# A change to a kernel

A Trainium2 kernel in Tile for eight cores. Each change is traced through the code before it is run; then its result is given, and at the end why.

## The inputs

From the reference program:

~~~python
kernel_name = 'mk_flamingo_gated_d1_seqx_r4_7771a1'
~~~

The reference program's inputs, by name, type and shape, before any split over the cores:

~~~text
x: bfloat16 [4, 1024, 256]
ctx_1024: bfloat16 [4, 154, 256]
g_xattn: bfloat16 [1]
g_ffn: bfloat16 [1]
L0_xattn_Wq: bfloat16 [256, 256]
L0_xattn_bq: bfloat16 [256]
L0_xattn_Wk: bfloat16 [256, 256]
L0_xattn_bk: bfloat16 [256]
L0_xattn_Wv: bfloat16 [256, 256]
L0_xattn_bv: bfloat16 [256]
L0_xattn_Wo: bfloat16 [256, 256]
L0_xattn_bo: bfloat16 [256]
L0_ffn_w_fc: bfloat16 [1024, 256]
L0_ffn_b_fc: bfloat16 [1024]
L0_ffn_w_proj: bfloat16 [256, 1024]
L0_ffn_b_proj: bfloat16 [256]
~~~

## The kernel

This version passes the check below.

~~~python
import contextlib
import ml_dtypes
import numpy as np
import concourse.bass as bass
import concourse.tile as tile
from concourse import mybir
from concourse.libnrt import PhysicalAddress, get_dma_mask_from_physical, logical_to_physical_core_id
ALL = ("core_a", "core_b", "hbm")
AB = ("core_a", "core_b")
GROUPS = [list(range(8))]
BF = mybir.dt.bfloat16
F32 = mybir.dt.float32
U16 = mybir.dt.uint16
U32 = mybir.dt.uint32
AF = mybir.ActivationFunctionType
OP = mybir.AluOpType
AX = mybir.AxisListType
B, S, D, H = 4, 1024, 256, 16
NK = 154
QR = NK // 2
NM = (S - NK) // 2
M0 = 128 - QR
FF = 1024
NEG = -1e10
TINY = float(2.0 ** -126)
ORDER = """
qb0 vPe x12 qb1 W11 qk0 x13 x11 qk2 rd0 qk3 rd2 qk4 rd3 qk1 rd4 kq6_0 bn2 kq6_1 rd1 ex6_0 ag2 kq0_0 vv2 bn1
ex6_1 rs2 ag1 qk5 vv1 kq0_1 ex0_0 nm2 rs1 rd5 bn3 y2 kq12_1 ag3 ex0_1 vv3 nm1 kq12_0 xr2 rs3 ex12_1 fs0 xe2
ex12_0 xc2 nm3 xa2:POOL y1 av fe0:DVE y3 xr1 tgl xt2 xe1 ps ri ob xr3 ot xe3 fs1 pe:ACT aT xc3 xv2:ACT xc1 wp
xa3:POOL xa1:DVE fe1:ACT F2_0 x10 bn0 F2_1 G2_0 ag0 vv0 xt3 rs0 R2_0 G2_1 xt1 xv3:DVE xv1:ACT e2_0 nm0 W8 F3_0
c2_0 R2_1 y0 A2_0:POOL F1_0 xr0 G3_0 e2_1 c2_1 xe0 F1_1 xc0 R3_0 G1_0 xa0:POOL T2_0 R1_0 A2_1:POOL G1_1 xt0
F3_1 e3_0 xv0:ACT c3_0 e1_0 V2_0:ACT c1_0 R1_1 F0_1 A1_0:POOL G3_1 e1_1 T2_1 c1_1 R3_1 G0_1 A3_0:POOL F0_0
V2_1:ACT e3_1 R0_1 T1_0 A1_1:POOL G0_0 S2_0 V1_0:DVE T3_0 R0_0 S1_0 V3_0:ACT c3_1 e0_1 e0_0 T1_1 A3_1:DVE S2_1
V1_1:ACT c0_0 c0_1 A0_0:POOL A0_1:DVE T3_1 S1_1 O2 V3_1:ACT T0_1 O1 T0_0 V0_1:ACT S3_0 V0_0:DVE S3_1 S0_0 O3
S0_1 O0
"""
SENT = (2, 1, 3, 0)
def input_shard_spec():
    return {
        "x": (AB, None, None),
        "ctx_1024": (AB, None, None),
        "L0_ffn_w_fc": (ALL, None),
        "L0_ffn_w_proj": (None, ALL),
    }
def _consts():
    eye = np.eye(128, dtype=np.float32)
    z = np.zeros((128, 120), np.float32)
    z[np.arange(128), 56 + np.arange(128) // 16] = 1.0
    toe = np.zeros((128, NK + QR), np.float32)
    u = np.arange(NK + QR)[None, :]
    q = np.arange(128)[:, None]
    toe[(u - QR) > q] = NEG
    return eye, z, toe
def kernel(tc: tile.TileContext, ins: dict, outs: list) -> None:
    nc = tc.nc
    out = outs[0]
    eye, z, toe = _consts()
    c0 = nc.inline_tensor(np.concatenate([eye, z], 1).astype(ml_dtypes.bfloat16), name="c_eye_z")
    c1 = nc.inline_tensor(toe[:QR].astype(ml_dtypes.bfloat16), name="c_toe")
    es = contextlib.ExitStack()
    with es:
        es.enter_context(tc.manual_schedule(engines={
            mybir.EngineType.PE, mybir.EngineType.DVE, mybir.EngineType.Activation, mybir.EngineType.Pool}))
        sb = es.enter_context(tc.sbuf_pool(name="sb", bufs=1))
        wk = es.enter_context(tc.sbuf_pool(name="wk", bufs=4))
        ph = es.enter_context(tc.psum_pool(name="ph", bufs=3))
        pt = es.enter_context(tc.psum_pool(name="pt", bufs=2))
        px = es.enter_context(tc.psum_pool(name="px", bufs=1))
        pf = es.enter_context(tc.psum_pool(name="pf", bufs=2))
        def hbank():
            return ph.tile([128, 512], F32, name="hbank", tag="hbank")
        def tbank():
            return pt.tile([128, 1024], BF, name="tbank", tag="tbank")
        def fbank():
            return pf.tile([128, 512], F32, name="fbank", tag="fbank")
        ones = sb.tile([128, 128], BF, name="ones")
        nc.vector.memset(ones[:], 1.0)
        mhalf = sb.tile([128, 4], F32, name="mhalf")
        nc.vector.memset(mhalf[:], -0.5)
        fb = px.tile([128, 128], F32, name="fillb", tag="fillb")
        def fill(lhsT, rhs, n):
            for _ in range(n):
                nc.tensor.matmul(fb[0:lhsT.shape[1], 0:rhs.shape[1]], lhsT=lhsT, rhs=rhs, start=True, stop=True)
        par_sp = nc.sync.partition_id() % 2
        ctx = sb.tile([QR, 2, D], BF, name="ctx")
        nc.scalar.dma_start(out=ctx[:], in_=ins["ctx_1024"][0].rearrange("(t p) d -> p t d", p=QR))
        wsh = sb.tile([128, 512], BF, name="wsh")
        nc.scalar.dma_start(out=wsh[:, 0:256], in_=ins["L0_ffn_w_fc"][:, :])
        nc.scalar.dma_start(out=wsh[:, 256:512].rearrange("p (h k) -> p h k", h=2),
                            in_=ins["L0_ffn_w_proj"][:, :].rearrange("(h p) k -> p h k", p=128))
        def wload(name, eng):
            t = sb.tile([128, 2, D], BF, name="w_" + name)
            eng.dma_start(out=t[:], in_=ins[name][:, :].rearrange("(t p) n -> p t n", p=128))
            return t
        xt = sb.tile([128, 4, D], BF, name="xt")
        xin = ins["x"][0]
        nc.sync.dma_start(out=xt[0:QR, 0, :], in_=xin[bass.ds(par_sp * QR + 2 * NM, QR), :])
        nc.sync.dma_start(out=xt[QR:128, 0, :], in_=xin[bass.ds(par_sp * NM, M0), :])
        cz = sb.tile([128, 248], BF, name="cz")
        nc.scalar.dma_start(out=cz[:], in_=c0[:])
        wkk = wload("L0_xattn_Wk", nc.scalar)
        wo = wload("L0_xattn_Wo", nc.scalar)
        wq = wload("L0_xattn_Wq", nc.sync)
        nc.sync.dma_start(out=xt[:, 1:4, :],
                          in_=xin[bass.ds(par_sp * NM + M0, 384), :].rearrange("(p t) d -> p t d", t=3))
        maskb = sb.tile([QR, NK], BF, name="maskb")
        nc.sync.dma_start(out=maskb[:], in_=c1[:, bass.ds(QR - par_sp * QR, NK)])
        warm = sb.tile([128, 1], F32, name="warm")
        nc.scalar.activation(out=warm[:], in_=mhalf[:, 0:1], func=AF.Tanh)
        g2 = sb.tile([128, 2], BF, name="g2")
        brow = sb.tile([1, 4, D], BF, name="brow")
        auxF = sb.tile([128, FF], BF, name="auxF")
        auxP = sb.tile([128, D], BF, name="auxP")
        nc.vector.memset(auxF[:], 0.0)
        nc.vector.memset(auxP[:], 0.0)
        nc.gpsimd.dma_start(out=brow[:, 2, :], in_=ins["L0_xattn_bv"][:].unsqueeze(0))
        wv = wload("L0_xattn_Wv", nc.gpsimd)
        for i, n in ((1, "L0_xattn_bk"), (0, "L0_xattn_bq"), (3, "L0_xattn_bo")):
            nc.gpsimd.dma_start(out=brow[:, i, :], in_=ins[n][:].unsqueeze(0))
        nc.gpsimd.dma_start(out=g2[:, 0:1], in_=ins["g_xattn"][:].unsqueeze(0).to_broadcast([128, 1]))
        nc.sync.dma_start(out=g2[:, 1:2], in_=ins["g_ffn"][:].unsqueeze(0).to_broadcast([128, 1]))
        nc.sync.dma_start(out=auxF[16:17, :], in_=ins["L0_ffn_b_fc"][:].unsqueeze(0))
        nc.sync.dma_start(out=auxP[64:65, :], in_=ins["L0_ffn_b_proj"][:].unsqueeze(0))
        ident = cz[:, 0:128]
        def Z(c, n):
            return cz[:, 128 + 56 - c:128 + 56 - c + n]
        txa = sb.tile([128, 4, 384], BF, name="txa")
        cha = sb.tile([128, 4, 128], BF, name="cha")
        nc.vector.memset(txa[:, :, 256:384], 0.0)
        nc.vector.memset(txa[:, :, 272:273], 1.0)
        nc.vector.memset(cha[:], 0.0)
        nc.vector.memset(cha[:, :, 64:65], 1.0)
        tx = [txa[:, t, :] for t in range(4)]
        ch = [cha[:, t, :] for t in range(4)]
        fill(ones[:], ones[:], 19)
        tg = sb.tile([128, 2], F32, name="tg")
        vP = sb.tile([QR, 2, H, 17], BF, name="vP")
        nc.vector.memset(vP[:, :, :, 16:17], 1.0)
        ys = [sb.tile([128, D], F32, name="y%d" % t) for t in range(4)]
        onek = sb.tile([1, NK], BF, name="onek")
        nc.vector.memset(onek[:], 1.0)
        x1 = sb.tile([128, 4, D], F32, name="x1")
        mv = sb.tile([128, 5, 2], F32, name="mv")
        st = sb.tile([128, 5, 6], F32, name="st")
        ve = sb.tile([128, 5], F32, name="ve")
        rs = sb.tile([128, 5], F32, name="rs")
        nmu = sb.tile([128, 5], F32, name="nmu")
        def bn(i):
            nc.vector.bn_stats(out=st[:, i, :], in_=x1[:, i, :])
        def ag(i):
            nc.vector.bn_aggr(out=mv[:, i, :], in_=st[:, i, :])
        def vv(i):
            nc.vector.tensor_scalar(out=ve[:, i:i + 1], in0=mv[:, i, 1:2], scalar1=1e-5, scalar2=None, op0=OP.add)
        def rstd(i):
            nc.gpsimd.tensor_tensor(out=rs[:, i:i + 1], in0=ve[:, i:i + 1], in1=mhalf[:, 0:1], op=OP.pow)
        def negmu(i):
            nc.vector.scalar_tensor_tensor(out=nmu[:, i:i + 1], in0=mv[:, i, 0:1], scalar=-1.0,
                                           in1=rs[:, i:i + 1], op0=OP.mult, op1=OP.mult)
        def norm(i, dst, src):
            nc.scalar.activation(out=dst, in_=src, func=AF.Identity, scale=rs[:, i:i + 1], bias=nmu[:, i:i + 1])
        def pnorm(i):
            negmu(i)
            norm(i, ys[i][:], x1[:, i, :])
        csp = fbank()
        for kk in range(2):
            for t in range(2):
                nc.tensor.matmul(csp[:, kk:kk + 1], lhsT=ctx[:, t, 128 * kk:128 * kk + 128],
                                 rhs=ones[0:QR, 0:1], start=(t == 0), stop=(t == 1))
        cmT = sb.tile([128, 2], BF, name="cmT")
        nc.vector.tensor_scalar(out=cmT[:], in0=csp[:, 0:2], scalar1=1.0 / NK, scalar2=None, op0=OP.mult)
        fill(ones[:], ones[:], 18)
        ctxTp = tbank()
        for kk in range(2):
            for t in range(2):
                nc.tensor.transpose(ctxTp[:, 256 * kk + 128 * t:256 * kk + 128 * t + QR],
                                    ctx[:, t, 128 * kk:128 * kk + 128], ident[0:QR, 0:QR])
        ctxT = sb.tile([128, 2, NK], BF, name="ctxT")
        nc.scalar.copy(out=ctxT[:].rearrange("p k (t j) -> p k t j", t=2),
                       in_=ctxTp[:, 0:512].rearrange("p (k t j) -> p k t j", k=2, t=2)[:, :, :, 0:QR])
        vmp = fbank()
        for m in range(2):
            nc.tensor.matmul(vmp[:, m:m + 1], lhsT=brow[:, 2, 128 * m:128 * m + 128], rhs=ones[0:1, 0:1],
                             start=True, stop=False)
            for kk in range(2):
                nc.tensor.matmul(vmp[:, m:m + 1], lhsT=wv[:, kk, 128 * m:128 * m + 128], rhs=cmT[:, kk:kk + 1],
                                 start=False, stop=(kk == 1))
        wam = sb.tile([128, 16], BF, name="wam")
        w3 = wsh[:].rearrange("p (b k) -> p b k", k=32)
        wc = sb.tile([128, 16], BF, name="wc")
        we = sb.tile([128, 16], BF, name="we")
        wt = sb.tile([128, 512], BF, name="wt")
        wt3 = wt[:].rearrange("p (b k) -> p b k", k=32)
        wqz = sb.tile([128, 512], BF, name="wqz")
        xn = sb.tile([128, D], BF, name="xn")
        vmB = sb.tile([128, 2, 128], BF, name="vmB")
        nc.vector.tensor_reduce(out=wam[:], in_=w3, axis=AX.X, op=OP.max, apply_absolute_value=True)
        nc.vector.bn_stats(out=st[:, 4, :], in_=xt[:, 0, :])
        nc.vector.tensor_scalar(out=we[:].bitcast(U16), in0=wam[:].bitcast(U16), scalar1=0x7F80,
                                scalar2=None, op0=OP.bitwise_and)
        nc.vector.bn_aggr(out=mv[:, 4, :], in_=st[:, 4, :])
        nc.vector.tensor_scalar(out=wc[:], in0=we[:], scalar1=TINY, scalar2=24.0, op0=OP.max, op1=OP.mult)
        nc.vector.tensor_scalar(out=ve[:, 4:5], in0=mv[:, 4, 1:2], scalar1=1e-5, scalar2=None, op0=OP.add)
        wcb = wc[:].unsqueeze(2).to_broadcast([128, 16, 32])
        nc.vector.tensor_tensor(out=wt3, in0=w3, in1=wcb, op=OP.add)
        rstd(4)
        negmu(4)
        norm(4, xn[:], xt[:, 0, :])
        nc.vector.tensor_copy(out=vmB[:], in_=vmp[:, 0:2].unsqueeze(2).to_broadcast([128, 2, 128]))
        nc.vector.tensor_tensor(out=wqz[:].rearrange("p (b k) -> p b k", k=32), in0=wt3, in1=wcb, op=OP.subtract)
        nc.scalar.activation(out=tg[:, 0:1], in_=g2[:, 0:1], func=AF.Tanh)
        vp = hbank()
        for t in range(2):
            nc.tensor.matmul(vp[0:QR, D * t:D * t + D], lhsT=ones[0:1, 0:QR], rhs=brow[:, 2, :],
                             start=(t == 0), stop=False)
        for t in range(2):
            for kk in range(2):
                nc.tensor.matmul(vp[0:QR, D * t:D * t + D], lhsT=ctxT[:, kk, QR * t:QR * t + QR],
                                 rhs=wv[:, kk, :], start=False, stop=(t + kk == 2))
        kp = fbank()
        for m in range(2):
            nc.tensor.matmul(kp[:, m * NK:m * NK + NK], lhsT=brow[:, 1, 128 * m:128 * m + 128],
                             rhs=onek[:], start=(m == 0), stop=False)
        for m in range(2):
            for kk in range(2):
                nc.tensor.matmul(kp[:, m * NK:m * NK + NK], lhsT=wkk[:, kk, 128 * m:128 * m + 128],
                                 rhs=ctxT[:, kk, :], start=False, stop=(m + kk == 2))
        kT = sb.tile([128, 2, NK], BF, name="kT")
        nc.scalar.copy(out=kT[:].rearrange("p m j -> p (m j)"), in_=kp[:, 0:2 * NK])
        cp = fbank()
        nc.tensor.matmul(cp[:, 0:256], lhsT=ones[0:1, 0:128], rhs=brow[:, 3, :], start=True, stop=False)
        qp = hbank()
        for m in range(2):
            nc.tensor.matmul(qp[:, m * QR:m * QR + QR], lhsT=brow[:, 0, 128 * m:128 * m + 128],
                             rhs=ones[0:1, 0:QR], start=(m == 0), stop=False)
        for kk in range(2):
            nc.tensor.matmul(cp[:, 0:256], lhsT=vmB[:, kk, :], rhs=wo[:, kk, :], start=False, stop=(kk == 1))
        xnTp = tbank()
        for kk in range(2):
            nc.tensor.transpose(xnTp[:, 128 * kk:128 * kk + QR], xn[0:QR, 128 * kk:128 * kk + 128],
                                ident[0:QR, 0:QR])
        xnT = sb.tile([128, 2, QR], BF, name="xnT")
        nc.scalar.copy(out=xnT[:], in_=xnTp[:, 0:256].rearrange("p (k j) -> p k j", k=2)[:, :, 0:QR])
        ctg = sb.tile([128, D], F32, name="ctg")
        nc.scalar.activation(out=ctg[:], in_=cp[:, 0:256], func=AF.Copy, scale=tg[:, 0:1])
        fill(ones[:], ones[:], 2)
        wtp = tbank()
        for i in range(4):
            nc.tensor.transpose(wtp[:, 128 * i:128 * i + 128], wqz[:, 128 * i:128 * i + 128], ident)
        wsend = sb.tile([128, 512], BF, name="wsend")
        nc.scalar.copy(out=wsend[:], in_=wtp[:, 0:512])
        wall = sb.tile([128, 8, 512], BF, name="wall")
        with tc.collective(replica_groups=GROUPS, shared_outs=[wall[:]], sems=1) as cc:
            inc = cc.remote_dma_broadcast_einops(wall[:], wsend[:], remote_sem=cc.sems[0],
                                                 repeat="R p f -> S p R f")
            cc.wait_inc(cc.sems[0], inc, acquire=[wall[:]])
        for m in range(2):
            for kk in range(2):
                nc.tensor.matmul(qp[:, m * QR:m * QR + QR], lhsT=wq[:, kk, 128 * m:128 * m + 128],
                                 rhs=xnT[:, kk, :], start=False, stop=(m + kk == 2))
        qbd = sb.tile([128, 2, 8, QR], BF, name="qbd")
        def qblock(m):
            nc.vector.tensor_tensor(
                out=qbd[:, m], in0=qp[:, m * QR:m * QR + QR].unsqueeze(1).to_broadcast([128, 8, QR]),
                in1=Z(0, 8).unsqueeze(2).to_broadcast([128, 8, QR]), op=OP.mult)
        rv = [sb.tile([128, 8, D], BF, name="rv%d" % t) for t in range(4)]
        for r in rv:
            nc.gpsimd.memset(r[:], 0.0)
        xqs = [sb.tile([128, 3, 128], BF, name="xq%d" % t) for t in range(4)]
        def expo(out_, amax):
            nc.vector.tensor_scalar(out=out_.bitcast(U32), in0=amax.bitcast(U32), scalar1=0x7F800000,
                                    scalar2=None, op0=OP.bitwise_and)
        def shift(out_, e, n):
            nc.vector.tensor_scalar(out=out_, in0=e.unsqueeze(2).to_broadcast([128, n, 2]),
                                    scalar1=TINY, scalar2=24.0, op0=OP.max, op1=OP.mult)
        amx = [sb.tile([128, 8], F32, name="amx%d" % t) for t in range(4)]
        ebx = [sb.tile([128, 8], F32, name="ebx%d" % t) for t in range(4)]
        def xred(t):
            nc.vector.tensor_reduce(out=amx[t][:], in_=ys[t][:].rearrange("p (b k) -> p b k", k=32),
                                    axis=AX.X, op=OP.max, apply_absolute_value=True)
        def xe(t):
            expo(ebx[t][:], amx[t][:])
        def xc(t):
            c3 = tx[t][:, 256:272].rearrange("p (b h) -> p b h", h=2)
            shift(c3, ebx[t][:], 8)
        def xa(t, eng):
            c3 = tx[t][:, 256:272].rearrange("p (b h) -> p b h", h=2)
            eng.tensor_tensor(out=tx[t][:, 0:256].rearrange("p (b k) -> p b k", k=32),
                              in0=ys[t][:].rearrange("p (b k) -> p b k", k=32),
                              in1=c3[:, :, 0:1].to_broadcast([128, 8, 32]), op=OP.add)
        xps = {}
        def copy(eng, out_, in_):
            if eng == "ACT":
                nc.scalar.copy(out=out_, in_=in_)
            else:
                nc.vector.tensor_copy(out=out_, in_=in_)
        def xtr(t):
            xp = xps[t] = tbank()
            for kk in range(3):
                nc.tensor.transpose(xp[:, 128 * kk:128 * kk + 128], tx[t][:, 128 * kk:128 * kk + 128], ident)
        def xv(t, eng):
            copy(eng, xqs[t][:].rearrange("p a b -> p (a b)"), xps[t][:, 0:384])
        negm = sb.tile([QR, H], BF, name="negm")
        pT = sb.tile([QR, 2, H, QR], BF, name="pT")
        rds = {}
        def qk(g):
            lp = hbank()
            hs = list(range(3 * g, min(3 * g + 3, H)))
            n = len(hs)
            reg = lp[0:QR, 0:n * NK].rearrange("p (h k) -> p h k", k=NK)
            rds[g] = (reg, hs[0], n)
            nc.tensor.matmul(reg, lhsT=ident[0:QR, 0:QR],
                             rhs=maskb[:].unsqueeze(1).to_broadcast([QR, n, NK]), start=True, stop=False)
            for i, h in enumerate(hs):
                nc.tensor.matmul(lp[0:QR, i * NK:(i + 1) * NK], lhsT=qbd[:, h // 8, h % 8, :],
                                 rhs=kT[:, h // 8, :], start=False, stop=(i == n - 1))
        def rd(g):
            reg, h0, n = rds[g]
            nc.vector.tensor_reduce(out=negm[:, h0:h0 + n], in_=reg, axis=AX.X, op=OP.max, negate=True)
        lts = {}
        def kq(h0, n, t):
            lt = lts[h0, t] = hbank()
            reg = lt[0:QR, 0:n * QR].rearrange("p (h k) -> p h k", k=QR)
            nc.tensor.matmul(reg, lhsT=maskb[:, QR * t:QR * t + QR],
                             rhs=ident[0:QR, 0:QR].unsqueeze(1).to_broadcast([QR, n, QR]),
                             start=True, stop=False)
            for a, b_ in ((h0, min(8, h0 + n)), (max(8, h0), h0 + n)):
                if a < b_:
                    nc.tensor.matmul(lt[0:QR, (a - h0) * QR:(b_ - h0) * QR],
                                     lhsT=kT[:, a // 8, QR * t:QR * t + QR],
                                     rhs=qbd[:, a // 8, a % 8:a % 8 + b_ - a, :], start=False, stop=False)
            for i in range(n):
                nc.tensor.matmul(lt[0:QR, i * QR:(i + 1) * QR],
                                 lhsT=negm[:, h0 + i:h0 + i + 1].to_broadcast([QR, QR]),
                                 rhs=ident[0:QR, 0:QR], start=False, stop=(i == n - 1))
        def ex(h0, n, t):
            nc.scalar.activation(out=pT[:, t, h0:h0 + n, :].rearrange("p h q -> p (h q)"),
                                 in_=lts[h0, t][0:QR, 0:n * QR], func=AF.Exp, scale=0.25)
        sps = {}
        def fsums(half):
            sp = sps[half] = fbank()
            for kk in range(2):
                nc.tensor.matmul(sp[0:16, :], lhsT=Z(8 * kk, 16),
                                 rhs=wall[:, 4 * half:4 * half + 4, 128 * kk:128 * kk + 128],
                                 start=(kk == 0), stop=(kk == 1))
        def negcopy(eng, out_, in_):
            if eng == "ACT":
                nc.scalar.activation(out=out_, in_=in_, func=AF.Copy, scale=-1.0)
            else:
                nc.vector.tensor_scalar(out=out_, in0=in_, scalar1=-1.0, scalar2=None, op0=OP.mult)
        def warmup(n):
            fill(ones[:], ones[:], n)
        def psums():
            sp = sps["p"] = fbank()
            for j in range(8):
                nc.tensor.matmul(sp[0:64, 0:256], lhsT=Z(8 * j, 64), rhs=wall[:, j, 256:512],
                                 start=(j == 0), stop=(j == 7))
        aT = sb.tile([128, 2, 128], BF, name="aT")
        nc.gpsimd.tensor_copy(out=aT[:, :, QR:128], in_=vmB[:, :, QR:128])
        att = {}
        rinv = sb.tile([QR, H], F32, name="rinv")
        ob = sb.tile([QR, H, 16], BF, name="ob")
        obf = ob[:].rearrange("p h d -> p (h d)")
        def av():
            op_ = fbank()
            att["op"] = op_[0:QR, 0:17 * H].rearrange("p (h d) -> p h d", d=17)
            for h in range(H):
                for t in range(2):
                    nc.tensor.matmul(op_[0:QR, 17 * h:17 * h + 17], lhsT=pT[:, t, h, :], rhs=vP[:, t, h, :],
                                     start=(t == 0), stop=(t == 1))
        def ri():
            nc.vector.reciprocal(out=rinv[:], in_=att["op"][:, :, 16])
        def obm():
            nc.vector.tensor_tensor(out=ob[:], in0=att["op"][:, :, 0:16],
                                    in1=rinv[:].unsqueeze(2).to_broadcast([QR, H, 16]), op=OP.mult)
        def otr():
            oTp = att["oT"] = tbank()
            for kk in range(2):
                nc.tensor.transpose(oTp[:, 128 * kk:128 * kk + QR], obf[:, 128 * kk:128 * kk + 128],
                                    ident[0:QR, 0:QR])
        def aTc():
            nc.vector.tensor_copy(out=aT[:, :, 0:QR],
                                  in_=att["oT"][:, 0:256].rearrange("p (k j) -> p k j", k=2)[:, :, 0:QR])
        def wom():
            wop = att["wo"] = fbank()
            nc.tensor.matmul(wop[:, 0:256], lhsT=ones[0:1, 0:128], rhs=brow[:, 3, :], start=True, stop=False)
            for kk in range(2):
                nc.tensor.matmul(wop[:, 0:256], lhsT=aT[:, kk, :], rhs=wo[:, kk, :], start=False, stop=(kk == 1))
        def gate(t, src):
            nc.vector.scalar_tensor_tensor(out=x1[:, t, :], in0=src[:, 0:256], scalar=tg[:, 0:1], in1=xt[:, t, :],
                                           op0=OP.mult, op1=OP.add)
        def plus(t):
            nc.gpsimd.tensor_tensor(out=x1[:, t, :], in0=xt[:, t, :], in1=ctg[:], op=OP.add)
        def vPe():
            nc.scalar.copy(out=vP[:, :, :, 0:16], in_=vp[0:QR, :].rearrange("p (t h d) -> p t h d", t=2, d=16))
        def tgl():
            nc.scalar.activation(out=tg[:, 1:2], in_=g2[:, 1:2], func=AF.Tanh)
            nc.scalar.activation(out=warm[:], in_=mhalf[:, 0:1], func=AF.Gelu)
        hfs = [sb.tile([128, 2, 512], F32, name="hf%d" % t) for t in range(4)]
        ths = [sb.tile([128, 2, 512], BF, name="th%d" % t) for t in range(4)]
        hqs = [sb.tile([128, 9, 128], BF, name="hq%d" % t) for t in range(4)]
        hps = {}
        def fc1(t, half):
            xq = xqs[t]
            hp = hps[t, half] = hbank()
            for kk in range(2):
                nc.tensor.matmul(hp[:], lhsT=xq[:, kk, :],
                                 rhs=wall[:, 4 * half:4 * half + 4, 128 * kk:128 * kk + 128],
                                 start=(kk == 0), stop=False)
            nc.tensor.matmul(hp[:], lhsT=xq[:, 2, :], rhs=auxF[:, 512 * half:512 * half + 512],
                             start=False, stop=True)
        def gelu(t, half):
            nc.scalar.activation(out=hfs[t][:, half, :], in_=hps[t, half][:], func=AF.Gelu)
        amh = [sb.tile([128, 2, 16], F32, name="amh%d" % t) for t in range(4)]
        def hred(t, half):
            nc.vector.tensor_reduce(out=amh[t][:, half, :], in_=hfs[t][:, half, :].rearrange("p (b k) -> p b k", k=32),
                                    axis=AX.X, op=OP.max, apply_absolute_value=True)
        ebh = [sb.tile([128, 2, 16], F32, name="ebh%d" % t) for t in range(4)]
        def he(t, half):
            expo(ebh[t][:, half, :], amh[t][:, half, :])
        def hc(t, half):
            shift(ch[t][:, 32 * half:32 * half + 32].rearrange("p (b h) -> p b h", h=2), ebh[t][:, half, :], 16)
        def hadd(t, half, eng):
            cb = ch[t][:, 32 * half:32 * half + 32].rearrange("p (b h) -> p b h", h=2)[:, :, 0:1]
            eng.tensor_tensor(out=ths[t][:, half, :].rearrange("p (b k) -> p b k", k=32),
                              in0=hfs[t][:, half, :].rearrange("p (b k) -> p b k", k=32),
                              in1=cb.to_broadcast([128, 16, 32]), op=OP.add)
        tps = {}
        def htr(t, half):
            tp = tps[t, half] = tbank()
            for j in range(4):
                nc.tensor.transpose(tp[:, 128 * j:128 * j + 128], ths[t][:, half, 128 * j:128 * j + 128], ident)
            if half:
                nc.tensor.transpose(tp[:, 512:640], ch[t], ident)
        def hv(t, half, eng):
            n = 640 if half else 512
            copy(eng, hqs[t][:].rearrange("p a b -> p (a b)")[:, 512 * half:512 * half + n],
                 tps[t, half][:, 0:n])
        fps = {}
        def fc2(t, half):
            hq = hqs[t]
            if half == 0:
                fps[t] = fbank()
            fp = fps[t]
            for j in range(4 * half, 4 * half + 4):
                nc.tensor.matmul(fp[:, 0:256], lhsT=hq[:, j, :], rhs=wall[:, j, 256:512],
                                 start=(j == 0), stop=False)
            if half:
                nc.tensor.matmul(fp[:, 0:256], lhsT=hq[:, 8, :], rhs=auxP[:], start=False, stop=True)
        obs = [sb.tile([128, D], BF, name="ob%d" % t) for t in range(4)]
        def final(t):
            nc.vector.scalar_tensor_tensor(out=obs[t][:], in0=fps[t][:, 0:256], scalar=tg[:, 1:2], in1=x1[:, t, :],
                                           op0=OP.mult, op1=OP.add)
        def receivers():
            for arm in tc.SwitchCoreId([mybir.EngineType.Pool], n=512):
                rank = arm.logical % 8
                phys = [logical_to_physical_core_id(arm.logical - rank + r, arm.node_id_4, trn_type="TRN2")
                        for r in range(8)]
                assert phys[rank] == arm.pa.phys, (phys, arm)
                dst = PhysicalAddress.from_phys(phys[0])
                masks = [get_dma_mask_from_physical(p, phys[0]) for p in phys]
                for i, t in enumerate(SENT):
                    cc.remote_dma(rv[t][:, rank, :], obs[t][:], remote_sem=cc.sems[i], pid=dst.pnc,
                                  routing_id=arm.pa.rid, dma_engine_mask=masks[rank])
                if rank == 0:
                    for i, t in enumerate(SENT):
                        cc.wait_inc(cc.sems[i], sum(m.bit_count() for m in masks), acquire=[rv[t][:]])
        def store(t):
            r4 = rv[t][:].rearrange("q (b p) d -> q p b d", p=2)
            om = out[:, 0:2 * NM, :].rearrange("b (p r) d -> r p b d", p=2)
            oa = out[:, 2 * NM:S, :].rearrange("b (p r) d -> r p b d", p=2)
            for p in range(2):
                if t == 0:
                    nc.sync.dma_start(out=oa[:, p], in_=r4[0:QR, p])
                    nc.sync.dma_start(out=om[0:M0, p], in_=r4[QR:128, p])
                else:
                    nc.sync.dma_start(out=om[M0:NM, p].rearrange("(q t) b d -> t q b d", t=3)[t - 1], in_=r4[:, p])
        tasks = {"vPe": vPe, "tgl": tgl, "ps": psums, "av": av, "ri": ri, "ob": obm, "ot": otr, "aT": aTc, "wp": wom,
                 "x10": lambda: gate(0, att["wo"]), "x11": lambda: gate(1, cp),
                 "x12": lambda: plus(2), "x13": lambda: plus(3),
                 "pe": lambda e: negcopy(e, auxP[0:64, :], sps["p"][0:64, 0:256])}
        def task(name, eng, idx):
            if name in tasks:
                return tasks[name](eng) if name == "pe" else tasks[name]()
            veng = nc.gpsimd if eng == "POOL" else nc.vector
            kind, rest = name[:2], name[2:]
            if kind in ("kq", "ex"):
                h0, t = (int(v) for v in rest.split("_"))
                return (kq if kind == "kq" else ex)(h0, min(6, H - h0), t)
            if kind == "fe":
                i = int(rest)
                return negcopy(eng, auxF[0:16, 512 * i:512 * i + 512], sps[i][0:16, :])
            if kind in ("xa", "xv"):
                return xa(int(rest), veng) if kind == "xa" else xv(int(rest), eng)
            simple = {"qb": qblock, "qk": qk, "rd": rd, "bn": bn, "ag": ag, "vv": vv, "rs": rstd, "nm": negmu,
                      "xr": xred, "xe": xe, "xc": xc, "xt": xtr, "fs": fsums}
            if kind in simple:
                return simple[kind](int(rest))
            c, rest = name[0], name[1:]
            if c == "y":
                t = int(rest)
                return norm(t, ys[t][:], x1[:, t, :])
            if c == "O":
                return final(int(rest))
            if c == "W":
                return fill(ones[:], ones[:], int(rest))
            t, h = (int(v) for v in rest.split("_"))
            if c == "A":
                return hadd(t, h, veng)
            if c == "V":
                return hv(t, h, eng)
            return {"F": fc1, "G": gelu, "R": hred, "e": he, "c": hc, "T": htr, "S": fc2}[c](t, h)
        with tc.collective(replica_groups=GROUPS, shared_outs=[r[:] for r in rv], sems=4) as cc:
            for i, item in enumerate(ORDER.split()):
                name, _, eng = item.partition(":")
                task(name, eng, i)
            receivers()
            for t in SENT:
                store(t)
~~~

## The check

Each version is built for the chip and then run in the instruction-level simulator with its race detector on. The run must end, and the outputs must be finite and agree with the reference within bounds. A version can fail by a data race, a semaphore race, a deadlock, NaN or inf, wrong values, a read of memory that it has not written, or a refusal by the build. The simulator fills memory that was never written with NaN and refuses most reads of bytes that still belong to an earlier tile. Tile gives a tile its slot at its first write; tiles of one tag take their slots in the order in which the code first writes them, while other ready work may be reordered; a deadlock over slots is found when the kernel is built.

## Change 1, to the kernel above

~~~diff
--- before.py
+++ after.py
@@ -81,7 +81,8 @@
         def fill(lhsT, rhs, n):
             for _ in range(n):
                 nc.tensor.matmul(fb[0:lhsT.shape[1], 0:rhs.shape[1]], lhsT=lhsT, rhs=rhs, start=True, stop=True)
-        par_sp = nc.sync.partition_id() % 2
+        pid_sp = nc.sync.partition_id()
+        par_sp = pid_sp % 2
         ctx = sb.tile([QR, 2, D], BF, name="ctx")
         nc.scalar.dma_start(out=ctx[:], in_=ins["ctx_1024"][0].rearrange("(t p) d -> p t d", p=QR))
         wsh = sb.tile([128, 512], BF, name="wsh")
@@ -263,8 +264,6 @@
                 out=qbd[:, m], in0=qp[:, m * QR:m * QR + QR].unsqueeze(1).to_broadcast([128, 8, QR]),
                 in1=Z(0, 8).unsqueeze(2).to_broadcast([128, 8, QR]), op=OP.mult)
         rv = [sb.tile([128, 8, D], BF, name="rv%d" % t) for t in range(4)]
-        for r in rv:
-            nc.gpsimd.memset(r[:], 0.0)
         xqs = [sb.tile([128, 3, 128], BF, name="xq%d" % t) for t in range(4)]
         def expo(out_, amax):
             nc.vector.tensor_scalar(out=out_.bitcast(U32), in0=amax.bitcast(U32), scalar1=0x7F800000,
@@ -514,5 +513,6 @@
                 name, _, eng = item.partition(":")
                 task(name, eng, i)
             receivers()
-            for t in SENT:
-                store(t)
+            with tc.If(pid_sp == 0):
+                for t in SENT:
+                    store(t)
~~~

### Trace

1. Hunk by hunk.
   - Hunk 1 splits `par_sp = nc.sync.partition_id() % 2` into `pid_sp` and `par_sp = pid_sp % 2`. It touches SP scalar values only.
   - Hunk 2 deletes four Pool memsets of `rv[0..3]`, each [128, 8, 256] BF in pool `sb`.
   - Hunk 3 puts the four `store(t)` calls under `with tc.If(pid_sp == 0):`. This touches the SP DMAs from `rv` to `out`. No PSUM bank, tag, shape or slice changes.

2. Hunk 1. For ids 0, 1, 5 and 7, `par_sp` is 0, 1, 1 and 1 as before. It still feeds `bass.ds(par_sp * QR + 2 * NM, QR)` and the mask slice `QR - par_sp * QR`. With QR = 77 the mask starts at 77 or 0, and 77 + 154 = 231 is the width of `toe`. `pid_sp` is never rewritten, and it belongs to SP, the engine that issues every DMA in `store`. This closes at once.

3. Hunk 2, the bytes. Which lines now write `rv` before `r4 = rv[t][:]` is read? Only `cc.remote_dma(rv[t][:, rank, :], obs[t][:], ...)`, run on every core with destination `phys[0]`.
   - Rank 0 fills column 0, rank 3 fills column 3, rank 7 fills column 7. Each column is 128 partitions by 256.
   - Over eight ranks all 8 x 256 elements of each `rv[t]` on core 0 are written, with no gap.
   - `store` reads partitions 0:77 and 77:128 for t = 0 and all 128 for t = 1, 2, 3, so every read byte on core 0 has a remote writer.

4. On cores 1 to 7 nothing writes `rv` any more. Does anything there still read it? The only readers are in `store`, now skipped where `pid_sp` is not 0. `cc.wait_inc(..., acquire=[rv[t][:]])` sits under `if rank == 0`. No unwritten read remains, provided `pid_sp == 0` and `rank == 0` pick the same core. `rank = arm.logical % 8` over `GROUPS = [list(range(8))]` gives 0 for partition 0, so the two agree.

5. Slot and address. Can `rv` be placed without a local memset? `shared_outs=[r[:] for r in rv]` names the four tiles to the collective. `wall` is likewise never written locally and enters through `shared_outs=[wall[:]]`, with a remote broadcast as its writer. The `rv` writer differs in sitting inside `tc.SwitchCoreId` arms, though the naming at the collective comes before them. `sb` has `bufs=1` and each `rv%d` has its own name, so no earlier tile owned those bytes. How the builder treats `shared_outs` internally is not printed.

6. Race on arrival. Could a sender write before core 0 is ready? The memset was the only local access ahead of the remote writes. With it gone, an early arrival meets no prior access on core 0. No hazard is added.

7. Order from arrival to store. On core 0 Pool waits for `sum(m.bit_count() for m in masks)` on `cc.sems[i]`, with i = 0..3 mapped to t = 2, 1, 3, 0, one semaphore per tile. The Trainium skill states that only the full count of a DMA semaphore means all data landed. The wait acquires `rv[t]`, and the SP store reads that tile, so Tile orders it after Pool even inside the If block. Cores 1 to 7 never took that wait before the change either.

8. Could the skipped branch hang? No remote increment or Pool wait lies in the body of the If; the senders run in `receivers()` before it, on all eight cores. A skipped branch leaves out SP's local DMAs and their completion counts, which Tile's If must balance. No other core waits for a store, so a cross-core cycle does not form. Whether an If is accepted within a collective is not printed, but `SwitchCoreId` already branches there.

9. Output. Before, cores 1 to 7 stored the memset zeros into `out`; now they leave `out` untouched. Could the check need those zeros? If each core's `out` were compared, zeros could not match a reference, yet the earlier version passes; so core 0 carries the answer. If outputs were summed over cores, unwritten memory would bring NaN. No printed line states a sum, and `out` on core 0 already covers all B = 4 batches and rows 0:1024.

10. Pool neighbours. The next Pool instruction, `nc.gpsimd.tensor_copy(out=aT[:, :, QR:128], in_=vmB...)`, reads `vmB` from VectorE and never `rv`. It loses nothing with the memsets.

11. Weighing. No certain fault was found. The riskiest new access is the read of `rv` on core 0 with no local initialisation; it closes on `cc.remote_dma(rv[t][:, rank, :], ...)` over eight ranks with the rank-0 `wait_inc`. Left over are the unwritten `out` on seven cores, which would show as NaN, and the builder's handling of the If. The forecast is a pass.

Verdict before the run: it passes the check (chance of passing: 71 in 100).

### Result

The version passed the check.

## Why change 1 passed

A near version read memory that it had not written, or went out of bounds:

~~~text
concourse.bass_interp.WorkerFailure: Worker process crashed during simulation: 6 (exit code 1)
Worker 6 raised RuntimeError: Attempt to read data for sbuf tensor rv2_309 (id: 54) accessed memory that's uninitialized
~~~

From that version to this one:

~~~diff
--- before.py
+++ after.py
@@ -82,5 +82,6 @@
             for _ in range(n):
                 nc.tensor.matmul(fb[0:lhsT.shape[1], 0:rhs.shape[1]], lhsT=lhsT, rhs=rhs, start=True, stop=True)
-        par_sp = nc.sync.partition_id() % 2
+        pid_sp = nc.sync.partition_id()
+        par_sp = pid_sp % 2
         ctx = sb.tile([QR, 2, D], BF, name="ctx")
         nc.scalar.dma_start(out=ctx[:], in_=ins["ctx_1024"][0].rearrange("(t p) d -> p t d", p=QR))
@@ -513,4 +514,5 @@
                 task(name, eng, i)
             receivers()
-            for t in SENT:
-                store(t)
+            with tc.If(pid_sp == 0):
+                for t in SENT:
+                    store(t)
~~~

The riskiest point is the store's read of `rv[t]`, which no core initialises locally any more. Three lines keep it right. On core 0, `cc.remote_dma(rv[t][:, rank, :], obs[t][:], ...)` runs on all eight ranks and fills columns 0 to 7. `cc.wait_inc(cc.sems[i], sum(m.bit_count() for m in masks), acquire=[rv[t][:]])` makes core 0's later reads of that tile wait for the count. On the other seven cores, whose copies nobody writes, `with tc.If(pid_sp == 0):` skips the only reader, `store`.

The near version shows what that guard prevents. It differs by two hunks: `pid_sp` and the If around the stores. Without them every core runs `store(t)`, and worker 6 stopped with "Attempt to read data for sbuf tensor rv2_309 ... uninitialized". The tile is `rv[2]`, by the name that `name="rv%d" % t` gives it, stored first by `SENT = (2, 1, 3, 0)`, and core 5 receives nothing into it, since every send goes to `phys[0]`. In the kernel before the change, `nc.gpsimd.memset(r[:], 0.0)` protected those same stores by giving the seven cores zeros to read. The rule, a refused read of never-written memory, comes from the check and the message.

The trace in hindsight. The forecast was right. Steps 3 and 4 decided it: eight writers fill core 0's tiles, and the If removes the readers elsewhere.

Step 7 is false in "On core 0 Pool waits for" and in "after Pool": `wait_inc` executes nothing by default and holds no engine; core 0's later reads of `rv[t]`, here the SP stores, wait for the count themselves. The ordering conclusion stands.

Step 7's "Cores 1 to 7 never took that wait before the change either" is false too. A read after the arms join waits on every core for the largest count that any arm announced, and the join pads the count on the cores whose arm announced none. The padding brings no data, so it does not make `rv` written there.

Steps 5, 8 and 9 left doubts about `shared_outs`, the If and the unwritten `out` on seven cores. The run settles them for the build and this check; a chip is not run.

To carry over. When a change removes the initialisation of a buffer that only one core receives into, check on every core that each remaining reader either waits for remote writes covering all its bytes or is skipped by a guard choosing the receiving core.
